# A change to a kernel

A Trainium2 kernel in raw Bass. Each change is traced through the code before it is run; then its result is given, and at the end why.

## The inputs

From the reference program:

~~~python
kernel_name = 'mk_early_fusion_d1_tok_img1024_r4_e3d413'
~~~

The reference program's inputs, by name, type and shape:

~~~text
x: float32 [32, 3, 96, 96]
txt: float32 [32, 32, 256]
L0_tok_g1: float32 [768]
L0_tok_b1: float32 [768]
L0_tok_W_mlp: float32 [768, 256]
L0_tok_b_mlp: float32 [256]
L0_tok_g2: float32 [256]
L0_tok_b2: float32 [256]
L0_attn_Wqkv: float32 [768, 256]
L0_attn_bqkv: float32 [768]
L0_attn_Wproj: float32 [256, 256]
L0_attn_bproj: float32 [256]
L0_ffn_w_gate: float32 [768, 256]
L0_ffn_w_up: float32 [768, 256]
L0_ffn_w_down: float32 [256, 768]
~~~

## The kernel

This version passes the check below. Parts that the changes do not touch are left out, as marked.

~~~python
from contextlib import ExitStack
import concourse.bass as bass
from concourse import mybir
P = 128
B, CH, IMG = 32, 3, 96
PS = 16
GRID = IMG // PS
N_IMG, N_TXT = GRID * GRID, 32
T = N_IMG + N_TXT
TOK = B * T
NT = TOK // P
D = 256
DC = D // P
PD = PS * PS * CH
KC = PD // P
HEADS, HD = 16, 16
# ... lines 17 to 20 left out
TP = HALF_B * GRID
BG = 4
NBG = B // BG
GT = BG * T
# ... lines 25 to 30 stand in the diff
MRING = 4
MAGIC = 12582912.0
MAGIC16 = MAGIC / 65536.0
NEG = -1e30
LN_EPS, TOK_EPS = 1e-5, -1e-5
f32, bf16, f16 = mybir.dt.float32, mybir.dt.bfloat16, mybir.dt.float16
ALU, ACT, AX = mybir.AluOpType, mybir.ActivationFunctionType, mybir.AxisListType
class Chain:
    def __init__(self, eng, sem):
        self.eng, self.sem, self.n, self.more = eng, sem, 0, 0
    def __call__(self, ins):
        self.n += 1
        ins.then_inc(self.sem, 1)
# ... lines 44 to 49 left out
def program(nc, x, txt, g1, b1, W_mlp, b_mlp, g2, b2, Wqkv, bqkv, Wproj, bproj, w_gate, w_up, w_down,
            scratch, out):
    ctx = ExitStack()
    with ctx:
        def sb(name, shape, dt=f32):
            return ctx.enter_context(nc.sbuf_tensor(name, shape, dt))
        sems = {}
        def sem(name):
            if name not in sems:
                sems[name] = ctx.enter_context(nc.semaphore(name))
            return sems[name]
# ... lines 61 to 67 stand in the diff
        pick = sb("pick", [KROWS, T], bf16)
        zero = sb("zero", [T, 1])
        negm = sb("negm", [T, 2, PAIRS])
# ... lines 71 to 79 stand in the diff
        rs = sb("rs", [P, 5, NT])
        mxs = sb("mxs", [P, 64])
        g1c = sb("g1c", [P, KC])
        b1c = sb("b1c", [P, KC])
        wsc = sb("wsc", [P, 3, 2, 48])
        arena = sb("arena", [P, 39936])
        def at(byte, cols, dt=f32, rows=P):
            size = {f32: 4, bf16: 2, f16: 2}[dt]
            assert byte % 4 == 0 and byte + cols * size <= 39936 * 4
            v = arena[0:rows, byte // 4:(byte + cols * size) // 4]
            return v if dt == f32 else v.bitcast(dt)
# ... lines 91 to 94 left out
        w_tokg = at(84480, KC * D).rearrange("p (k d) -> p k d", k=KC)
        b1_e = at(90624, KC * TP).rearrange("p (k t) -> p k t", k=KC)
        y = [at(92928 + 6144 * t, GRID * D, rows=TP).rearrange("p (w d) -> p w d", w=GRID) for t in (0, 1)]
        g2_b, b2_b, bmlp_b, bias_b = (at(105216 + 1024 * k, D, rows=TP) for k in range(4))
# ... lines 99 to 124 stand in the diff
        upT = at(95232, DC * HID).rearrange("p (c o) -> p c o", c=DC)
        downT = at(101376, MC * D).rearrange("p (c o) -> p c o", c=MC)
        gate = at(0, MC * TOK).rearrange("p (m n) -> p m n", m=MC)
        sig = [at(52224 + 6528 * s, MC * GT).rearrange("p (m n) -> p m n", m=MC) for s in (0, 1)]
        up = at(107520, MC * TOK).rearrange("p (m n) -> p m n", m=MC)
        ps = ctx.enter_context(nc.psum_tensor("ps", [P, 8, 512], f32))
        def ps16(bank):
            return ps[:, bank, :].bitcast(bf16)
# ... lines 133 to 136 left out
        assert len(names) <= 64
        C = {n: sc[:, k:k + 1] for k, n in enumerate(names)}
        tok_groups = [(t, w) for t in (0, 1) for w in range(GRID)]
        LN1 = [(0, 8), (8, 17)]
# ... lines 141 to 156 stand in the diff
            V.tensor_copy(x8T[:, :, P * a:P * b],
                          ps16(n % 2)[:, 0:2 * P * (b - a)].rearrange("p (c n) -> p c n", c=DC)).then_inc(
# ... lines 159 to 161 left out
        def _(sp):
# ... lines 163 to 194 left out
            def fill(hp):
                s, m, row = hp % 2, hp // 4, 32 * (hp % 4)
                for c in range(4):
                    sp.dma_start(ks[s][32 * c:32 * c + 32, :], qk[1][c % 2][row:row + 32, m, :]).then_inc(
                        sem(f"qk_filled{s}"), 16)
                    for j in (0, 1):
                        sp.dma_start(qb[s][32 * c + 16 * j:32 * c + 16 * j + 16, j, :],
                                     qk[0][c // 2][row + 16 * j:row + 16 * j + 16, m, :]).then_inc(
                            sem(f"qk_filled{s}"), 16)
            sp.wait_ge(sem("qb_zeroed"), 2)
            sp.wait_ge(sem("qk_low"), 4)
            sp.wait_ge(sem("qk_high"), 4)
            fill(0)
# ... lines 208 to 222 stand in the diff
                    sem("stored"), 16)
            sp.wait_ge(sem("stored"), 16 * NT)
        @block.gpsimd
        def _(pool):
            chain = Chain(pool, sem("pool_chain"))
            def spread(v, rows):
                return v.rearrange("(a n) -> a n", a=1).broadcast_to([rows, v.shape[0]])
            for dst, src in ((g1c[:, :], g1), (b1c[:, :], b1)):
                v = src.rearrange("(a p c) -> c p a", a=2, c=CH)
                for c in range(CH):
                    pool.dma_start(dst[:, 2 * c:2 * c + 2], v[c], allow_slow_non_contiguous=True).then_inc(sem("param_in"), 16)
            for dst, src, rows in ((bmlp_b, b_mlp, TP), (g2_b, g2, TP), (b2_b, b2, TP), (bproj_b[:, :], bproj, P)):
                pool.dma_start(dst, spread(src, rows)).then_inc(sem("param_in"), 16)
            pool.dma_start(scratch[:, N_IMG:T, :], txt).then_inc(sem("txt_stored"), 16)
# ... lines 237 to 260 stand in the diff
            chain(pool.memset(mask_k[:, :, :], 0.0))
            chain(pool.affine_select(out=mask_k[0:T, :, :], in_=mask_k[0:T, :, :], compare_op=ALU.is_ge,
                                     fill=NEG, base=0, pattern=[[0, MRING * PAIRS], [1, T]],
                                     channel_multiplier=-1))
            chain(pool.memset(pick[:, :], 0.0))
            chain(pool.affine_select(out=pick[:, :], in_=pick[:, :], compare_op=ALU.not_equal, fill=1.0,
                                     base=0, pattern=[[-1, T]], channel_multiplier=1))
# ... lines 268 to 277 stand in the diff
                    sem("w_allmax"), 1)
                pool.wait_ge(sem("w_scale"), n + 1)
                chain(pool.tensor_scalar(raw, raw, C["i" + key], MAGIC, ALU.mult, ALU.add))
                if n == 0:
# ... lines 282 to 292 stand in the diff
                pool.wait_ge(sem("blk_scale"), k + 1)
                chain(pool.tensor_tensor(t, w, wsc[:, k, 1, :].unsqueeze(2).broadcast_to([P, 48, 32]), ALU.mult))
                chain(pool.tensor_scalar(wtmp, wtmp, 1.0, MAGIC, ALU.mult, ALU.add))
                chain(pool.tensor_scalar(wtmp, wtmp, 1.0, -MAGIC, ALU.mult, ALU.add))
                pool.tensor_tensor(w, t, wsc[:, k, 0, :].unsqueeze(2).broadcast_to([P, 48, 32]), ALU.mult).then_inc(
                    sem("ffn_w"), 1)
                pool.wait_ge(sem("ffn_w"), k + 1)
            def all_max(key, ready, n):
                pool.wait_ge(sem(ready), n)
                pool.partition_all_reduce(C[key], C[key], P, bass.bass_isa.ReduceOp.absmax).then_inc(
                    sem(f"{key}_all"), 1)
# ... lines 304 to 311 stand in the diff
                m, half = n // 2, n % 2
                which, tile = m % 2, m // 2
# ... lines 314 to 330 stand in the diff
                if not (isinstance(i, int) and i == 0 and k < 2):
                    pool.wait_ge(sem("mt_done"), UNITS * i + k - 1)
                n0, r, p = negm[:, s, :], negm_r[:, s, :], negm_p[:, s, :]
                zeros = zero[:, :].broadcast_to([T, PAIRS])
                chain(pool.tensor_tensor(p[:, 0:8], n0, zeros, ALU.add))
                chain(pool.tensor_tensor(r[:, 0:8], n0, p[:, 0:8], ALU.subtract))
# ... lines 337 to 363 stand in the diff
                pool.wait_ge(sem("gate_y"), n + 1)
                g = gate[:, :, GT * n:GT * (n + 1)]
                pool.tensor_scalar(g, g, 1.0, -MAGIC, ALU.mult, ALU.add).then_inc(sem("gate_int"), 1)
# ... lines 367 to 369 left out
            for n in range(NBG):
                g = gate[:, :, GT * n:GT * (n + 1)]
                pool.tensor_scalar(g, g, C["rh"], MAGIC, ALU.mult, ALU.add).then_inc(sem("hid_y"), 1)
            all_max("am7", "p_max", 1)
        @block.scalar
        def _(act):
# ... lines 376 to 388 left out
            for g in range(12):
# ... lines 390 to 398 left out
                b0 = 2 * (g % 2)
                act.activation(xT[g % 2].rearrange("p (a k) t -> p a (k t)", a=2),
                               ps[:, b0:b0 + 2, 0:3 * TP], ACT.Copy).then_inc(sem("xT"), 1)
# ... lines 402 to 404 left out
            act.wait_ge(sem("w_T"), 1)
            act.activation(wqkvT[:, 0, :], ps16(0)[:, 0:3 * D], ACT.Copy).then_inc(sem("wqkvT"), 1)
# ... lines 407 to 413 stand in the diff
                act.wait_ge(sem("rstd"), 5 + n)
                for t in range(a, b):
                    act.activation(x1[:, t, :], h[:, t, :], ACT.Identity, bias=rs[:, 4, t:t + 1],
                                   scale=rs[:, 3, t:t + 1]).then_inc(sem("x1"), 1)
            act.wait_ge(sem("ix"), 1)
            for a, b in QUADS:
                act.activation(x1[:, a:b, :], x1[:, a:b, :], ACT.Identity, bias=C["magic"],
                               scale=C["ix"]).then_inc(sem("x1_y"), 1)
            act.wait_ge(sem("qk_scale"), 1)
            for n in range(8):
# ... lines 424 to 428 left out
                    act.wait_ge(sem("qk_high"), n - 1)
                act.activation(qk32[n % 2].rearrange("p (a n) -> p a n", a=4),
# ... lines 431 to 441 stand in the diff
                if not (isinstance(i, int) and i == 0 and k < 2):
                    act.wait_ge(sem("pv_done"), UNITS * i + k - 1)
# ... lines 444 to 461 stand in the diff
                    out_o(0, k - 1)
            with act.Fori(1, TURNS) as i:
# ... lines 464 to 481 stand in the diff
                for t in range(a, b):
                    act.activation(x2[:, t, :], h[:, t, :], ACT.Identity, bias=rs[:, 4, t:t + 1],
                                   scale=rs[:, 3, t:t + 1]).then_inc(sem("x2"), 1)
            act.wait_ge(sem("ix2"), 1)
            for n, (a, b) in enumerate(TWOS):
                act.activation(x2[:, a:b, :], x2[:, a:b, :], ACT.Identity, bias=C["magic"],
# ... lines 488 to 494 stand in the diff
                g = gate[:, :, bass.ds(GT * n, GT)]
                act.activation(g, g, ACT.Identity, bias=C["magic"], scale=C["rg"]).then_inc(sem("gate_y"), 1)
            def sigmoid(n):
# ... lines 498 to 500 left out
                act.activation(sig[n % 2], gate[:, :, GT * n:GT * (n + 1)], ACT.Sigmoid,
                               scale=C["sg"]).then_inc(sem("sigm"), 1)
# ... lines 503 to 519 left out
                act.activation(g, g, ACT.Identity, bias=C["nmagic"]).then_inc(sem("hid_int"), 1)
                act.activation(u, u, ACT.Identity, bias=C["magic"], scale=C["ru"]).then_inc(sem("up_y"), 1)
# ... lines 522 to 524 left out
                act.activation(u, u, ACT.Identity, bias=C["nmagic"]).then_inc(sem("prod_int"), 1)
        @block.vector
        def _(dve):
# ... lines 528 to 556 left out
            V.tensor_tensor(w_tokg, w_tok, g1c[:, :].unsqueeze(2).broadcast_to([P, KC, D]), ALU.mult).then_inc(
# ... lines 558 to 560 left out
            chain(V.tensor_tensor(bias_b, ps[0:TP, 6, 0:D], bmlp_b, ALU.add))
            for n, (name, raw, key) in enumerate((("wqkv_in", qkv_raw, "qkv"), ("wproj_in", proj_raw, "proj"))):
# ... lines 563 to 569 stand in the diff
                dve.wait_ge(sem("w_allmax"), n + 1)
                scale(f"am{n}", "s" + key, "i" + key, 127.0, 1e-8).then_inc(sem("w_scale"), 1)
            for k in range(3):
# ... lines 573 to 577 left out
                V.reciprocal(inv, s).then_inc(sem("blk_scale"), 1)
            def y_group(g):
# ... lines 580 to 583 left out
                ins.then_inc(sem("y_out"), 1)
# ... lines 585 to 613 left out
            V.tensor_reduce(C["am2"], mxs[:, 0:2], axis=AX.X, op=ALU.max).then_inc(sem("x1_max"), 1)
            dve.wait_ge(sem("am2_all"), 1)
            scale("am2", "sx", "ix", 127.0, 1e-8).then_inc(sem("ix"), 1)
            dve.wait_ge(sem("ix"), 1)
            chain(V.tensor_tensor(C["t0"], C["sx"], C["sqkv"], ALU.mult))
# ... lines 619 to 624 left out
            chain(V.reciprocal(C["if2"], C["t2"]))
            chain(V.tensor_tensor(C["sk"], C["t0"], C["f"], ALU.mult))
# ... lines 627 to 635 stand in the diff
                if n:
                    x8_out(dve, V, n - 1)
            x8_out(dve, V, len(QUADS) - 1)
# ... lines 639 to 648 left out
            def row_max(i, k):
# ... lines 650 to 653 left out
                V.tensor_reduce(negm[:, k % 2, :].rearrange("p (a r) -> p a r", a=2),
                                ps[0:T, b0:b0 + 2, 0:GT].rearrange("p a (r k) -> p a r k", k=T),
                                axis=AX.X, op=ALU.max, negate=True).then_inc(sem("negm"), 1)
            def place(i, k):
                dve.wait_ge(sem("mt_done"), UNITS * i + k + 1)
                if not (isinstance(i, int) and i == 0 and k < MRING):
                    dve.wait_ge(sem("st_done"), UNITS * i + k + 1 - MRING)
                r = ring(k)
                V.tensor_tensor(
# ... lines 663 to 712 stand in the diff
            V.tensor_reduce(C["am4"], mxs[:, 0:len(LN2)], axis=AX.X, op=ALU.max).then_inc(sem("x2_max"), 1)
            dve.wait_ge(sem("am4_all"), 1)
            scale("am4", "sx2", "ix2", 32767.0, 1e-12).then_inc(sem("ix2"), 1)
            for n, (a, b) in enumerate(TWOS):
                dve.wait_ge(sem("x2_T"), n + 1)
                V.tensor_scalar(x2T[:, :, P * a:P * b],
                                ps[:, n % 4, 0:2 * P * (b - a)].rearrange("p (c n) -> p c n", c=DC),
                                -MAGIC, None, ALU.add).then_inc(sem("x2T"), 1)
            def part_max(which, src, n, m):
                dve.wait_ge(sem(f"{which}_out"), 3 * n + m + 1)
                dve.wait_ge(sem("x2_max"), 1)
                V.tensor_reduce(mxs[:, bass.ds(3 * n + m, 1)], src[:, 2 * m:2 * m + 2, bass.ds(GT * n, GT)],
                                axis=AX.XY, op=ALU.max, apply_absolute_value=True).then_inc(
# ... lines 726 to 733 left out
                chain(V.tensor_scalar(C["t0"], C[mx], unit_scale, 1.0 / 32767.0, ALU.mult, ALU.mult))
                chain(V.tensor_scalar(C[s], C["t0"], 1e-12, None, ALU.max))
# ... lines 736 to 787 left out
        def _(pe):
            mm, tr = nc.tensor.matmul, nc.tensor.transpose
            pe.wait_ge(sem("ident"), 1)
# ... lines 791 to 804 left out
            ins.then_inc(sem("bias_mm"), 1)
            pe.wait_ge(sem("wtok_g"), 1)
            for g in range(12):
# ... lines 808 to 812 left out
                for k in range(KC):
                    ins = mm(ps[0:TP, 4 + g % 2, 0:D], xT[g % 2][:, k, :], w_tokg[:, k, :], start=k == 0,
                             stop=k == KC - 1)
                ins.then_inc(sem("tok_mm"), 1)
            pe.wait_ge(sem("w_int"), 1)
            for c in range(DC):
# ... lines 819 to 829 stand in the diff
                pe.wait_ge(sem("x8"), n + 1)
                if n >= 2:
                    pe.wait_ge(sem("x8T"), n - 1)
                for t in range(a, b):
                    for c in range(DC):
                        ins = tr(ps16(n % 2)[:, P * (b - a) * c + P * (t - a):P * (b - a) * c + P * (t - a + 1)],
                                 x8[:, t, P * c:P * (c + 1)], ident16[:, :])
                ins.then_inc(sem("x8_T"), 1)
            pe.wait_ge(sem("x8T"), len(QUADS))
            pe.wait_ge(sem("wprojT"), 1)
# ... lines 840 to 856 left out
                    pe.wait_ge(sem("vals"), n - 7)
# ... lines 858 to 862 left out
            pe.wait_ge(sem("vals"), B // 2)
            pe.wait_ge(sem("masks"), 1)
# ... lines 865 to 880 left out
                    pe.wait_ge(sem("rows"), UNITS * i + k)
                tr(ps16(7)[MROW:KROWS, 0:T], negm_p[:, k % 2, :], ident16[0:T, 0:T]).then_inc(
                    sem("mt_done"), 1)
            def scores_T(i, k):
                s, j0 = k // 8, GT * (k % 8)
                pe.wait_ge(sem("rows"), UNITS * i + k + 1)
                if not (isinstance(i, int) and i == 0 and k < 1):
                    pe.wait_ge(sem("probs"), UNITS * i + k)
                for a in (0, 1):
                    mm(ps[0:T, 4 + a, 0:GT], pick[:, :], mask_k[:, ring(k), GT * a:GT * (a + 1)], start=True,
                       stop=False)
                    for b in (0, 1):
                        c0 = j0 + T * (2 * a + b)
                        ins = mm(ps[0:T, 4 + a, 2 * T * b:2 * T * (b + 1)].rearrange("p (j q) -> p j q", j=2),
                                 ks[s][:, c0:c0 + T], qb[s][:, :, c0:c0 + T], start=False, stop=b == 1)
                ins.then_inc(sem("st_done"), 1)
# ... lines 897 to 911 stand in the diff
                    if lag <= k and k - lag < until:
                        f(i, k - lag)
                    elif k < lag and not isinstance(i, int):
# ... lines 915 to 922 left out
            pe.wait_ge(sem("probs"), UNITS * TURNS)
            pe.wait_ge(sem("o_out"), UNITS * TURNS)
            pe.wait_ge(sem("rows"), UNITS * TURNS)
            jobs = [(k, c, r) for k in (0, 1) for c in range(DC) for r in range(6)] + \
                   [(2, c, r) for c in range(MC) for r in range(DC)]
            for n in range(9):
                if n % 3 == 0:
                    pe.wait_ge(sem("ffn_w"), n // 3 + 1)
                if n >= 3:
                    pe.wait_ge(sem("ffnwT"), n - 2)
                for q in range(4):
                    k, c, r = jobs[4 * n + q]
# ... lines 935 to 949 stand in the diff
                if n >= 4:
                    pe.wait_ge(sem("x2T"), n - 3)
                for c in range(DC):
                    for t in range(a, b):
                        o = P * ((b - a) * c + t - a)
                        ins = tr(ps[:, n % 4, o:o + P], x2[:, t, P * c:P * (c + 1)], ident[:, :])
                ins.then_inc(sem("x2_T"), 1)
            pe.wait_ge(sem("x2T"), len(TWOS))
            pe.wait_ge(sem("ffnwT"), 9)
# ... lines 959 to 1002 left out
~~~

## The check

Each version is built for the chip and then run in the instruction-level simulator with its race detector on. The run must end, and the outputs must be finite and agree with the reference within bounds. A version can fail by a data race, a semaphore race, a deadlock, NaN or inf, wrong values, a read of memory that it has not written, or a refusal by the build. The simulator fills memory that was never written with NaN and refuses most reads of bytes that still belong to an earlier tile.

## Change 1, to the kernel above

~~~diff
--- before.py
+++ after.py
@@ -25,6 +25,8 @@
 PAIRS = 2 * BG
 UNITS = 16
 TURNS = HEADS // 4
+PIECES = 4
+VC = HD + 1
 MROW = 96
 MPARTS = 3
 KROWS = MROW + MPARTS * PAIRS
@@ -61,7 +63,7 @@
         h = sb("h", [P, NT, D])
         ffn_w = sb("ffn_w", [P, 3, 1536])
         wqkvT = sb("wqkvT", [P, DC, 3 * D], bf16)
-        wprojT = sb("wprojT", [P, TURNS, D], bf16)
+        wprojT = sb("wprojT", [P, DC, D], bf16)
         ident = sb("ident", [P, P])
         ident16 = sb("ident16", [P, P], bf16)
         bproj_b = sb("bproj_b", [P, D])
@@ -71,9 +73,6 @@
         negm_r = sb("negm_r", [T, 2, PAIRS])
         negm_p = sb("negm_p", [T, 2, MPARTS * PAIRS], bf16)
         qk_bias = sb("qk_bias", [P, 4])
-        v_bias = sb("v_bias", [P, TURNS])
-        v_sel = sb("v_sel", [P, 4])
-        v_rows = sb("v_rows", [P, 1])
         sc = sb("sc", [P, 64])
         st = sb("st", [P, NT * 6])
         mv = sb("mv", [P, NT, 2])
@@ -99,26 +98,27 @@
         qkv_raw = at(109312, 1536)
         proj_raw = at(115456, 512)
         qkv_int = at(117504, 1536, bf16).rearrange("p (r f) -> p r f", r=6)
-        proj_int = at(120576, 1024, bf16).rearrange("p (r h e) -> p r h e", r=2, e=32)
+        proj_int = at(120576, 512, bf16).rearrange("p (r f) -> p r f", r=2)
         x1 = at(0, NT * D).rearrange("p (t d) -> p t d", t=NT)
         x8 = at(18432, NT * D, bf16).rearrange("p (t d) -> p t d", t=NT)
         x8T = at(27136, DC * TOK, bf16).rearrange("p (c n) -> p c n", c=DC)
         qk32 = [at(4352 * k, 1088) for k in (0, 1)]
         qk = [[at(36864 + 8704 * (2 * a + b), 2 * TOK, f16).rearrange("p (m n) -> p m n", m=2)
                for b in (0, 1)] for a in (0, 1)]
-        vals = at(71680, B * D, rows=T).rearrange("p (b f) -> p b f", b=B)
-        qb = [at(104448 + 8704 * s, 2 * TOK, f16).rearrange("p (j n) -> p j n", j=2) for s in (0, 1)]
-        ks = [at(121856 + 4352 * s, TOK, f16) for s in (0, 1)]
-        pt = [at(130560 + 2176 * s, PAIRS * T, rows=T) for s in (0, 1)]
-        vst = at(149760, 512, rows=T).rearrange("p (s n) -> p s n", s=2)
+        vals = at(71680, B * HEADS * VC, rows=T).rearrange("p (b h e) -> p b h e", b=B, h=HEADS)
+        qb = [at(106496 + 8704 * s, 2 * TOK, f16).rearrange("p (j n) -> p j n", j=2) for s in (0, 1)]
+        ks = [at(123904 + 4352 * s, TOK, f16) for s in (0, 1)]
+        pt = [at(132608 + 2176 * s, PAIRS * T, rows=T) for s in (0, 1)]
+        rec = [at(136960 + 128 * s, 32, rows=T).rearrange("p (b j) -> p b j", j=2) for s in (0, 1)]
+        vbias_b = at(137472, D, rows=T)
         mask_q = at(151808, GT, bf16, rows=T)
         mask_k = at(152352, MRING * PAIRS * T, bf16, rows=KROWS).rearrange(
             "p (r n) -> p r n", r=MRING)
         own = at(156704, PAIRS * T, bf16)
-        ot = at(0, TURNS * TOK)
-        sums = at(134912, TOK)
+        ot = at(0, TURNS * B * 4 * VC, rows=T).rearrange("p (i b f) -> p i b f", i=TURNS, b=B)
         wtmp = at(143616, 1536)
-        o8 = at(36864, TURNS * TOK, bf16).rearrange("p (i n) -> p i n", i=TURNS)
+        oy = at(107520, B * D, rows=T).rearrange("p (c b f) -> p c b f", c=DC, b=B)
+        o8T = at(36864, DC * TOK, bf16).rearrange("p (c n) -> p c n", c=DC)
         x2 = at(54272, NT * D).rearrange("p (t d) -> p t d", t=NT)
         x2T = at(71680, DC * TOK).rearrange("p (c n) -> p c n", c=DC)
         gateT = at(89088, DC * HID).rearrange("p (c o) -> p c o", c=DC)
@@ -141,16 +141,26 @@
         LN2 = [(0, 5), (5, 9), (9, 13), (13, 17)]
         QUADS = [(0, 4), (4, 8), (8, 12), (12, 16), (16, 17)]
         TWOS = [(t, min(t + 2, NT)) for t in range(0, NT, 2)]
+        INV_AT = [(4 * p + 9) % UNITS for p in range(PIECES)]
+        SCALE_AT = [(4 * p + 10) % UNITS for p in range(PIECES)]
+        MAX_AT = [(4 * p + 12) % UNITS for p in range(PIECES)]
         def ring(k):
             return k % MRING
-        def shift_sums(sp, i):
-            sp.wait_ge(sem("o_out"), UNITS * (i + 1))
-            if i:
-                sp.wait_ge(sem("o_scaled"), i)
-            for g in range(4):
-                sp.dma_start(sums[32 * g:32 * g + 16, :],
-                             ot[32 * g + 16:32 * g + 32, TOK * i:TOK * (i + 1)]).then_inc(
-                    sem("sums_in"), 16)
+        def piece(i, p, a=0, b=HD):
+            hp, b0 = p // 2, (B // 2) * (p % 2)
+            v = ot[:, bass.ds(i, 1), b0:b0 + B // 2, 2 * VC * hp:2 * VC * (hp + 1)]
+            return v.rearrange("p i b (j e) -> p (i b) j e", e=VC)[:, :, :, a:b]
+        def piece_bias(i, p):
+            return vbias_b[:, bass.ds(4 * HD * i + 2 * HD * (p // 2), 2 * HD)].rearrange(
+                "p (j e) -> p j e", e=HD).unsqueeze(1).broadcast_to([T, B // 2, 2, HD])
+        def o_int(n, i):
+            b0, f0 = 2 * BG * n, 4 * HD * (i % 2)
+            return (ot[:, i, b0:b0 + 2 * BG, :].rearrange("p b (h e) -> p b h e", e=VC)[:, :, :, 0:HD],
+                    oy[:, i // 2, b0:b0 + 2 * BG, f0:f0 + 4 * HD].rearrange("p b (h e) -> p b h e", e=HD))
+        def o8_move(n):
+            return (o8T[:, :, GT * n:GT * (n + 1)], ps[:, 2 * (n % 2):2 * (n % 2) + 2, 0:GT])
+        def over(r):
+            return r.unsqueeze(3).broadcast_to([T, B // 2, 2, HD])
         def x8_out(dve, V, n):
             a, b = QUADS[n]
             dve.wait_ge(sem("x8_T"), n + 1)
@@ -208,15 +218,10 @@
             fill(1)
             sp.wait_ge(sem("qk_low"), 8)
             sp.wait_ge(sem("qk_high"), 8)
-            sp.wait_ge(sem("sums_set"), 1)
-            for i in range(TURNS):
-                if i:
-                    shift_sums(sp, i - 1)
+            for i in range(TURNS - 1):
                 for s in (0, 1):
-                    if i + 1 < TURNS:
-                        sp.wait_ge(sem("st_done"), UNITS * i + 8 * (s + 1))
-                        fill(2 * (i + 1) + s)
-            shift_sums(sp, TURNS - 1)
+                    sp.wait_ge(sem("st_done"), UNITS * i + 8 * (s + 1))
+                    fill(2 * (i + 1) + s)
             for t in range(NT):
                 sp.wait_ge(sem("final"), t + 1)
                 sp.dma_start(out.rearrange("b n d -> (b n) d")[P * t:P * (t + 1)], h[:, t, :]).then_inc(
@@ -237,24 +242,15 @@
             pool.dma_start(qk_bias[:, :], bqkv[0:2 * D].rearrange("(m p) -> p m", p=P),
                            allow_slow_non_contiguous=True).then_inc(
                 sem("bias_in"), 16)
-            chain(pool.memset(v_bias[:, :], 0.0))
-            for g in range(4):
-                pool.dma_start(v_bias[32 * g:32 * g + 16, :],
-                               bqkv[2 * D:3 * D].rearrange("(i g p) -> g p i", g=4, p=HD)[g],
-                               allow_slow_non_contiguous=True).then_inc(
-                    sem("bias_in"), 16)
+            pool.dma_start(vbias_b, spread(bqkv[2 * D:3 * D], T)).then_inc(sem("bias_in"), 16)
             chain(pool.memset(ident[:, :], 0.0))
             chain(pool.affine_select(out=ident[:, :], in_=ident[:, :], compare_op=ALU.not_equal, fill=1.0,
                                      base=0, pattern=[[-1, P]], channel_multiplier=1))
             pool.tensor_copy(ident16[:, :], ident[:, :]).then_inc(sem("ident"), 1)
+            chain(pool.memset(C["am3"], 0.0))
             pool.memset(C["magic"], MAGIC).then_inc(sem("consts"), 1)
             chain(pool.memset(zero[:, :], 0.0))
             pool.memset(C["nmagic"], -MAGIC).then_inc(sem("consts"), 1)
-            chain(pool.memset(v_sel[:, :], 1.0))
-            chain(pool.affine_select(out=v_sel[:, :], in_=v_sel[:, :], compare_op=ALU.is_ge, fill=0.0, base=0,
-                                     pattern=[[-32, 4]], channel_multiplier=1))
-            chain(pool.affine_select(out=v_sel[:, :], in_=v_sel[:, :], compare_op=ALU.is_ge, fill=0.0,
-                                     base=HD - 1, pattern=[[32, 4]], channel_multiplier=-1))
             chain(pool.memset(mask_q[:, :], 0.0))
             chain(pool.affine_select(out=mask_q[:, :], in_=mask_q[:, :], compare_op=ALU.is_ge, fill=NEG,
                                      base=0, pattern=[[0, BG], [-1, T]], channel_multiplier=1))
@@ -268,10 +264,12 @@
             chain(pool.memset(pick[MROW:KROWS, :], 1.0))
             chain(pool.memset(own[:, :], 0.0))
             for part in range(MPARTS):
-                chain(pool.affine_select(out=own[:, :], in_=own[:, :], compare_op=ALU.not_equal, fill=1.0,
+                ins = (pool.affine_select(out=own[:, :], in_=own[:, :], compare_op=ALU.not_equal, fill=1.0,
                                          base=-MROW - PAIRS * part, pattern=[[-1, PAIRS], [0, T]],
                                          channel_multiplier=1))
-            pool.memset(vst[:, :, :], 1.0).then_inc(sem("masks"), 1)
+                if part < MPARTS - 1:
+                    chain(ins)
+            ins.then_inc(sem("masks"), 1)
             for n, (key, raw) in enumerate((("qkv", qkv_raw), ("proj", proj_raw))):
                 pool.wait_ge(sem("w_max"), n + 1)
                 pool.partition_all_reduce(C[f"am{n}"], C[f"am{n}"], P, bass.bass_isa.ReduceOp.absmax).then_inc(
@@ -282,11 +280,8 @@
                     pool.tensor_scalar(qkv_int, raw.rearrange("p (r f) -> p r f", r=6), 1.0, -MAGIC,
                                        ALU.mult, ALU.add).then_inc(sem("w_int"), 1)
                 else:
-                    chain(pool.memset(proj_int, 0.0))
-                    for r in range(2):
-                        pool.tensor_scalar(proj_int[:, r, :, 0:HD],
-                                           raw[:, D * r:D * (r + 1)].rearrange("p (h e) -> p h e", e=HD),
-                                           1.0, -MAGIC, ALU.mult, ALU.add).then_inc(sem("w_int"), 1)
+                    pool.tensor_scalar(proj_int, raw.rearrange("p (r f) -> p r f", r=2), 1.0, -MAGIC,
+                                       ALU.mult, ALU.add).then_inc(sem("w_int"), 1)
             def ffn_weight(k):
                 w = ffn_w[:, k, :].rearrange("p (b e) -> p b e", e=32)
                 t = wtmp.rearrange("p (b e) -> p b e", e=32)
@@ -304,8 +299,11 @@
             all_max("bmx", "bias_max", 1)
             ffn_weight(0)
             ffn_weight(1)
+            ffn_weight(2)
             all_max("am2", "x1_max", 1)
             pool.wait_ge(sem("w_T"), 2)
+            pool.wait_ge(sem("h_in1"), 16)
+            pool.memset(vals[:, :, :, HD:VC], 1.0).then_inc(sem("ones"), 1)
             for s in (0, 1):
                 pool.memset(qb[s], 0.0).then_inc(sem("qb_zeroed"), 1)
             for n in range(8):
@@ -314,17 +312,6 @@
                 pool.wait_ge(sem("qk_f32"), n + 1)
                 pool.tensor_scalar(qk[which][0][:, tile, 1088 * half:1088 * (half + 1)], qk32[n % 2],
                                    1.0, 0.0, ALU.mult, ALU.add).then_inc(sem("qk_high"), 1)
-            pool.memset(sums, 1.0).then_inc(sem("sums_set"), 1)
-            def stage_values(i, k):
-                s, bg, j0 = k % 2, k % 8, 32 * (k // 8)
-                if not (isinstance(i, int) and i == 0 and k < 2):
-                    pool.wait_ge(sem("pv_done"), UNITS * i + k - 1)
-                pool.wait_ge(sem("vals"), B // 2)
-                pool.tensor_copy(
-                    vst[:, s, :].rearrange("p (b j e) -> p b j e", b=BG, j=2)[:, :, :, 0:HD],
-                    vals[:, BG * bg:BG * (bg + 1), :].rearrange("p b (t f) -> p b t f", t=TURNS)[
-                        :, :, bass.ds(i, 1), j0:j0 + 32].rearrange("p b t (j e) -> p b (t j) e", j=2)
-                ).then_inc(sem("vst_ready"), 1)
             def split_maxima(i, k):
                 s = k % 2
                 pool.wait_ge(sem("negm"), UNITS * i + k + 1)
@@ -337,27 +324,33 @@
                 chain(pool.tensor_tensor(p[:, 8:16], r[:, 0:8], zeros, ALU.add))
                 pool.tensor_tensor(p[:, 16:24], r[:, 0:8], p[:, 8:16], ALU.subtract).then_inc(
                     sem("negm_parts"), 1)
-            def scale_o(i):
-                pool.wait_ge(sem("sums_inv"), i)
-                pool.wait_ge(sem("sums_in"), 64)
-                pool.tensor_tensor(ot[:, bass.ds((i - 1) * TOK, TOK)], ot[:, bass.ds((i - 1) * TOK, TOK)],
-                                   sums, ALU.mult).then_inc(sem("o_scaled"), 1)
+            def scale_o(i, p):
+                pool.wait_ge(sem("rec"), PIECES * i + p + 1)
+                pool.wait_ge(sem("o_out"), 4)
+                o = piece(i, p)
+                pool.tensor_tensor(o, o, over(rec[p % 2]), ALU.mult).then_inc(sem("o_scaled"), 1)
+                pool.wait_ge(sem("o_scaled"), PIECES * i + p + 1)
+                pool.wait_ge(sem("bias_in"), 32)
+                pool.tensor_tensor(o, o, piece_bias(i, p), ALU.add).then_inc(sem("o_biased"), 1)
             for k in range(UNITS):
                 split_maxima(0, k)
-                if k >= 2:
-                    stage_values(0, k - 2)
+                for p in (0, 1):
+                    if k == SCALE_AT[p]:
+                        scale_o(0, p)
             with pool.Fori(1, TURNS) as i:
                 chain.enter(i, 3 * UNITS)
                 for k in range(UNITS):
                     split_maxima(i, k)
-                    stage_values(i - 1 if k < 2 else i, (k - 2) % UNITS)
-                    if k == 8:
-                        scale_o(i)
+                    for p in range(PIECES):
+                        if k == SCALE_AT[p]:
+                            scale_o(i if p < 2 else i - 1, p)
                 chain.leave(TURNS - 1, 3 * UNITS)
-            for k in (UNITS - 2, UNITS - 1):
-                stage_values(TURNS - 1, k)
-            ffn_weight(2)
-            all_max("am3", "o_max", TURNS)
+            scale_o(TURNS - 1, 2)
+            all_max("am3", "o_maxed", 1)
+            pool.wait_ge(sem("io"), 1)
+            for n in range(NBG // 2):
+                pool.tensor_scalar(o_int(n, 0)[1], o_int(n, 0)[0], C["io"][0:T], MAGIC, ALU.mult,
+                                   ALU.add).then_inc(sem("oy_pool"), 1)
             all_max("am4", "x2_max", 1)
             all_max("am5", "gate_max", 1)
             for n in range(NBG):
@@ -407,7 +400,7 @@
             act.activation(wqkvT[:, 1, :], ps16(1)[:, 0:3 * D], ACT.Copy).then_inc(sem("wqkvT"), 1)
             act.wait_ge(sem("w_T"), 2)
             act.activation(wprojT[:, :, :],
-                           ps16(2)[:, 0:1024].rearrange("p (i o) -> p i o", i=TURNS),
+                           ps16(2)[:, 0:DC * D].rearrange("p (c o) -> p c o", c=DC),
                            ACT.Copy).then_inc(sem("wprojT"), 1)
             for n, (a, b) in enumerate(LN1):
                 root(5 + n, P, a, b)
@@ -431,11 +424,12 @@
                                ps[:, 4 * (n % 2):4 * (n % 2) + 4, 0:GT], ACT.Identity,
                                bias=qk_bias[:, 2 * which + tile:2 * which + tile + 1],
                                scale=C["sk" if which else "sq"]).then_inc(sem("qk_f32"), 1)
+            act.wait_ge(sem("ones"), 1)
             for n in range(B // 2):
                 act.wait_ge(sem("v_mm"), n + 1)
-                act.activation(vals[:, 2 * n:2 * n + 2, :],
-                               ps[0:T, n % 8, :].rearrange("p (b f) -> p b f", b=2),
-                               ACT.Copy).then_inc(sem("vals"), 1)
+                act.activation(vals[:, 2 * n:2 * n + 2, :, 0:HD],
+                               ps[0:T, n % 8, :].rearrange("p (b h e) -> p b h e", b=2, e=HD),
+                               ACT.Copy, scale=C["sv"][0:T]).then_inc(sem("vals"), 1)
             def exps(i, k):
                 s = k % 2
                 act.wait_ge(sem("st_done"), UNITS * i + k + 1)
@@ -444,18 +438,13 @@
                 act.activation(pt[s].rearrange("p (a n) -> p a n", a=2), ps[0:T, 4:6, 0:GT], ACT.Exp,
                                scale=C["if2"][0:T]).then_inc(sem("probs"), 1)
             def out_o(i, k):
-                r = 64 * (k // 8)
+                hp, b0 = k // 8, BG * (k % 8)
                 act.wait_ge(sem("pv_done"), UNITS * i + k + 1)
                 act.wait_ge(sem("v_mm"), B // 2)
-                act.activation(ot[r:r + 64, bass.ds(TOK * i + GT * (k % 8), GT)], ps[r:r + 64, 6, 0:GT],
-                               ACT.Copy).then_inc(sem("o_out"), 1)
-            def bias_o(i, a=0, b=TOK):
-                act.wait_ge(sem("o_scaled"), i)
-                act.wait_ge(sem("bias_in"), 80)
-                act.activation(ot[:, bass.ds((i - 1) * TOK + a, b - a)],
-                               ot[:, bass.ds((i - 1) * TOK + a, b - a)], ACT.Identity,
-                               bias=v_bias[:, bass.ds(i - 1, 1)], scale=C["sv"]).then_inc(sem("o_biased"), 1)
-            act.wait_ge(sem("bias_in"), 80)
+                act.activation(
+                    ot[:, bass.ds(i, 1), b0:b0 + BG, 2 * VC * hp:2 * VC * (hp + 1)].rearrange("p i b f -> p (i b) f"),
+                    ps[0:T, 6 + k % 2, 0:PAIRS * VC].rearrange("p (b f) -> p b f", b=BG),
+                    ACT.Copy).then_inc(sem("o_out"), 1)
             for k in range(UNITS):
                 exps(0, k)
                 if k:
@@ -464,18 +453,22 @@
                 for k in range(UNITS):
                     exps(i, k)
                     out_o(i - 1 if k == 0 else i, (k - 1) % UNITS)
-                    if k == 13:
-                        bias_o(i)
             out_o(TURNS - 1, UNITS - 1)
-            bias_o(TURNS)
-            act.wait_ge(sem("io"), 1)
-            for n, (a, b) in enumerate(QUADS):
-                o = ot.rearrange("p (i n) -> p i n", i=TURNS)[:, :, P * a:P * b]
-                act.activation(o, o, ACT.Identity, bias=C["magic"], scale=C["io"]).then_inc(sem("o_y"), 1)
             for n in range(9):
                 act.wait_ge(sem("ffnw_mm"), n + 1)
                 act.activation((gateT, upT, downT)[n // 3].rearrange("p c o -> p (c o)")[
                     :, 512 * (n % 3):512 * (n % 3 + 1)], ps[:, 4 + n % 3, :], ACT.Copy).then_inc(sem("ffnwT"), 1)
+            act.wait_ge(sem("io"), 1)
+            def o8_act(n):
+                act.wait_ge(sem("o8_T"), n + 1)
+                act.activation(o8_move(n)[0], o8_move(n)[1], ACT.Identity, bias=C["nmagic"]).then_inc(
+                    sem("o8_act"), 1)
+            for n in range(NBG // 2):
+                act.activation(o_int(n, 1)[1], o_int(n, 1)[0], ACT.Identity, bias=C["magic"][0:T],
+                               scale=C["io"][0:T]).then_inc(sem("oy_act"), 1)
+                if n:
+                    o8_act(2 * n - 1)
+            o8_act(NBG - 1)
             for n, (a, b) in enumerate(LN2):
                 root(7 + n, P, a, b)
                 act.wait_ge(sem("rstd"), 7 + n)
@@ -488,7 +481,7 @@
                                scale=C["ix2"]).then_inc(sem("x2_y"), 1)
             def out_ffn(which, dst, n, m, first):
                 act.wait_ge(sem(f"{which}_mm"), 3 * n + m + 1)
-                act.wait_ge(sem("o8"), len(QUADS))
+                act.wait_ge(sem("o8_T"), NBG)
                 act.activation(dst[:, 2 * m:2 * m + 2, bass.ds(GT * n, GT)], ps[:, 2 * m:2 * m + 2, 0:GT],
                                ACT.Copy).then_inc(sem(f"{which}_out"), 1)
             def gate_y(n):
@@ -563,7 +556,7 @@
                 dve.wait_ge(sem(name), 16)
                 V.tensor_reduce(C[f"am{n}"], raw, axis=AX.X, op=ALU.max, apply_absolute_value=True).then_inc(
                     sem("w_max"), 1)
-            dve.wait_ge(sem("bias_in"), 80)
+            dve.wait_ge(sem("bias_in"), 32)
             V.tensor_reduce(C["bmx"], qk_bias[:, :], axis=AX.X, op=ALU.max, apply_absolute_value=True).then_inc(
                 sem("bias_max"), 1)
             for n, key in enumerate(("qkv", "proj")):
@@ -627,9 +620,7 @@
             chain(V.tensor_scalar(C["sq"], C["sk"], 1.0 / HD ** 0.5, None, ALU.mult))
             chain(V.tensor_scalar(qk_bias[:, 0:2], qk_bias[:, 0:2], C["f"], 1.0 / HD ** 0.5, ALU.mult, ALU.mult))
             chain(V.tensor_scalar(qk_bias[:, 2:4], qk_bias[:, 2:4], C["f"], None, ALU.mult))
-            dve.wait_ge(sem("masks"), 1)
-            chain(V.tensor_reduce(v_rows[:, :], v_sel[:, :], axis=AX.X, op=ALU.add))
-            V.tensor_tensor(C["sv"], C["t0"], v_rows[:, :], ALU.mult).then_inc(sem("qk_scale"), 1)
+            V.tensor_tensor(C["sv"], C["sx"], C["sqkv"], ALU.mult).then_inc(sem("qk_scale"), 1)
             for n, (a, b) in enumerate(QUADS):
                 dve.wait_ge(sem("x1_y"), n + 1)
                 V.tensor_scalar(x8[:, a:b, :], x1[:, a:b, :], -MAGIC, None, ALU.add).then_inc(sem("x8"), 1)
@@ -663,50 +654,67 @@
                     mask_k[MROW:KROWS, r, :].rearrange("p (r q) -> p r q", q=T),
                     ps16(7)[MROW:KROWS, 0:T].unsqueeze(1).broadcast_to([MPARTS * PAIRS, PAIRS, T]),
                     own[MROW:KROWS, :].rearrange("p (r q) -> p r q", q=T), ALU.mult).then_inc(sem("rows"), 1)
-            def sums_inv(i):
-                dve.wait_ge(sem("sums_in"), 64 * i)
-                V.reciprocal(sums, sums).then_inc(sem("sums_inv"), 1)
-            def o_max(i):
-                dve.wait_ge(sem("o_biased"), i)
+            def sums_inv(i, p):
+                dve.wait_ge(sem("o_out"), UNITS * i + 4 * (p + 1))
+                if not (isinstance(i, int) and i == 0 and p < 2):
+                    dve.wait_ge(sem("o_scaled"), PIECES * i + p - 1)
+                V.reciprocal(rec[p % 2].unsqueeze(3), piece(i, p, HD, VC)).then_inc(sem("rec"), 1)
+            def o_max(i, p):
+                dve.wait_ge(sem("o_biased"), PIECES * i + p + 1)
                 dve.wait_ge(sem("x1_max"), 1)
-                V.tensor_reduce(mxs[:, bass.ds(i - 1, 1)], ot[:, bass.ds((i - 1) * TOK, TOK)], axis=AX.X,
+                V.tensor_reduce(mxs[0:T, bass.ds(PIECES * i + p, 1)], piece(i, p), axis=AX.XYZ,
                                 op=ALU.max, apply_absolute_value=True).then_inc(sem("o_max"), 1)
             for k in range(UNITS):
                 row_max(0, k)
                 if k:
                     place(0, k - 1)
+                for p in (0, 1):
+                    if k == INV_AT[p]:
+                        sums_inv(0, p)
+                if k == MAX_AT[0]:
+                    o_max(0, 0)
             with dve.Fori(1, TURNS) as i:
                 for k in range(UNITS):
                     row_max(i, k)
                     place(i - 1 if k == 0 else i, (k - 1) % UNITS)
-                    if k == 6:
-                        sums_inv(i)
-                    if k == 15:
-                        o_max(i)
+                    for p in range(PIECES):
+                        if k == INV_AT[p]:
+                            sums_inv(i if p < 2 else i - 1, p)
+                        if k == MAX_AT[p]:
+                            o_max(i if p < 1 else i - 1, p)
             place(TURNS - 1, UNITS - 1)
-            dve.wait_ge(sem("sums_in"), 64 * TURNS)
-            last = ot[:, (TURNS - 1) * TOK:TURNS * TOK]
-            V.reciprocal(sums, sums).then_inc(sem("sums_inv"), 1)
-            dve.wait_ge(sem("sums_inv"), TURNS)
-            V.tensor_tensor(last, last, sums, ALU.mult).then_inc(sem("o_scaled"), 1)
-            dve.wait_ge(sem("o_biased"), TURNS)
-            chain(V.tensor_reduce(mxs[:, TURNS - 1:TURNS], last, axis=AX.X, op=ALU.max,
-                                  apply_absolute_value=True))
-            dve.wait_ge(sem("o_max"), TURNS - 1)
-            V.tensor_reduce(C["am3"], mxs[:, 0:TURNS], axis=AX.X, op=ALU.max).then_inc(sem("o_max"), 1)
+            n, (i, p) = PIECES * TURNS, (TURNS - 1, PIECES - 1)
+            sums_inv(i, 2)
+            o_max(i, 1)
+            sums_inv(i, p)
+            dve.wait_ge(sem("rec"), n)
+            o = piece(i, p)
+            dve.wait_ge(sem("o_biased"), n - 1)
+            V.tensor_tensor(o, o, over(rec[p % 2]), ALU.mult).then_inc(sem("o_scaled"), 1)
+            dve.wait_ge(sem("o_scaled"), n)
+            V.tensor_tensor(o, o, piece_bias(i, p), ALU.add).then_inc(sem("o_biased"), 1)
+            o_max(i, 2)
+            o_max(i, p)
+            dve.wait_ge(sem("o_max"), n)
+            V.tensor_reduce(C["am3"][0:T], mxs[0:T, 0:n], axis=AX.X, op=ALU.max).then_inc(sem("o_maxed"), 1)
             dve.wait_ge(sem("am3_all"), 1)
             scale("am3", "so", "io", 127.0, 1e-8).then_inc(sem("io"), 1)
             dve.wait_ge(sem("io"), 1)
+            def o8_dve(n):
+                dve.wait_ge(sem("o8_T"), n + 1)
+                V.tensor_scalar(*o8_move(n), -MAGIC, None, ALU.add).then_inc(sem("o8_dve"), 1)
+            for n in range(NBG // 2):
+                for i in (2, 3):
+                    V.tensor_scalar(o_int(n, i)[1], o_int(n, i)[0], C["io"][0:T], MAGIC, ALU.mult,
+                                    ALU.add).then_inc(sem("oy_dve"), 1)
+                if n:
+                    o8_dve(2 * n - 2)
+            o8_dve(NBG - 2)
             chain(V.tensor_tensor(C["sop"], C["so"], C["sproj"], ALU.mult))
-            otv = ot.rearrange("p (i n) -> p i n", i=TURNS)
-            for n, (a, b) in enumerate(QUADS):
-                dve.wait_ge(sem("o_y"), n + 1)
-                V.tensor_scalar(o8[:, :, P * a:P * b], otv[:, :, P * a:P * b], -MAGIC, None, ALU.add).then_inc(
-                    sem("o8"), 1)
             for n, (a, b) in enumerate(LN2):
                 for t in range(a, b):
                     dve.wait_ge(sem("proj_mm"), t + 1)
-                    V.scalar_tensor_tensor(h[:, t, :], ps[:, t % 4, 0:D], C["sop"], h[:, t, :], ALU.mult,
+                    V.scalar_tensor_tensor(h[:, t, :], ps[:, 4 + t % 4, 0:D], C["sop"], h[:, t, :], ALU.mult,
                                            ALU.add).then_inc(sem("h2"), 1)
                 dve.wait_ge(sem("h2"), b)
                 layer_norm(n, 7, a, b, "x2", x2, n)
@@ -819,11 +827,11 @@
                 for r in range(6):
                     ins = tr(ps16(c)[:, P * r:P * (r + 1)], qkv_int[:, r, P * c:P * (c + 1)], ident16[:, :])
             ins.then_inc(sem("w_T"), 1)
-            pe.wait_ge(sem("w_int"), 3)
-            for i in range(TURNS):
+            pe.wait_ge(sem("w_int"), 2)
+            for c in range(DC):
                 for r in range(2):
-                    ins = tr(ps16(2)[:, D * i + P * r:D * i + P * (r + 1)],
-                             proj_int[:, r, 4 * i:4 * i + 4, :].rearrange("p h e -> p (h e)"), ident16[:, :])
+                    ins = tr(ps16(2)[:, D * c + P * r:D * c + P * (r + 1)], proj_int[:, r, P * c:P * (c + 1)],
+                             ident16[:, :])
             ins.then_inc(sem("w_T"), 1)
             pe.wait_ge(sem("wqkvT"), 2)
             for n, (a, b) in enumerate(QUADS):
@@ -897,15 +905,14 @@
             def values(i, k):
                 hp = k // 8
                 pe.wait_ge(sem("probs"), UNITS * i + k + 1)
-                pe.wait_ge(sem("vst_ready"), UNITS * i + k + 1)
-                if not (isinstance(i, int) and i == 0 and k < 1):
-                    pe.wait_ge(sem("o_out"), UNITS * i + k)
+                if not (isinstance(i, int) and i == 0 and k < 2):
+                    pe.wait_ge(sem("o_out"), UNITS * i + k - 1)
                 for b in range(BG):
                     for j in (0, 1):
                         r = 2 * b + j
-                        ins = mm(ps[32 * (2 * hp + j):32 * (2 * hp + j) + 32, 6, T * b:T * (b + 1)],
-                                 vst[:, k % 2, 32 * r:32 * r + 32], pt[k % 2][:, T * r:T * (r + 1)],
-                                 start=True, stop=True)
+                        ins = mm(ps[0:T, 6 + k % 2, VC * r:VC * (r + 1)], pt[k % 2][:, T * r:T * (r + 1)],
+                                 vals[:, BG * (k % 8) + b, bass.ds(4 * i + 2 * hp + j, 1), :].rearrange(
+                                     "p h e -> p (h e)"), start=True, stop=True)
                 ins.then_inc(sem("pv_done"), 1)
             def step(i, k, until=UNITS):
                 for f, lag in ((scores, 0), (maxima, 1), (scores_T, 3), (values, 4)):
@@ -935,15 +942,32 @@
                     w = ffn_w[:, k, :].rearrange("p (r f) -> p r f", r=DC if k == 2 else 6)
                     ins = tr(ps[:, 4 + n % 3, P * q:P * (q + 1)], w[:, r, P * c:P * (c + 1)], ident[:, :])
                 ins.then_inc(sem("ffnw_mm"), 1)
-            for n, (a, b) in enumerate(QUADS):
-                pe.wait_ge(sem("o8"), n + 1)
-                for t in range(a, b):
+            pe.wait_ge(sem("ffnwT"), 9)
+            t = 0
+            for n in range(NBG + 1):
+                if n < NBG:
+                    if n % 2 == 0:
+                        pe.wait_ge(sem("oy_act"), n // 2 + 1)
+                        pe.wait_ge(sem("oy_pool"), n // 2 + 1)
+                        pe.wait_ge(sem("oy_dve"), n + 2)
+                    if n >= 2:
+                        pe.wait_ge(sem(("o8_dve", "o8_act")[n % 2]), n // 2)
+                    for c in range(DC):
+                        for b in range(BG):
+                            ins = tr(ps[:, 2 * (n % 2) + c, T * b:T * (b + 1)],
+                                     oy[:, c, BG * n + b, :], ident[0:T, 0:T])
+                    ins.then_inc(sem("o8_T"), 1)
+                if n:
+                    pe.wait_ge(sem(("o8_act", "o8_dve")[n % 2]), (n + 1) // 2)
+                while n and t < NT and P * (t + 1) <= GT * n:
                     if t >= 4:
                         pe.wait_ge(sem("h2"), t - 3)
-                    for i in range(TURNS):
-                        ins = mm(ps[:, t % 4, 0:D], o8[:, i, P * t:P * (t + 1)], wprojT[:, i, :], start=i == 0,
-                                 stop=i == TURNS - 1)
+                    for c in range(DC):
+                        ins = mm(ps[:, 4 + t % 4, 0:D], o8T[:, c, P * t:P * (t + 1)], wprojT[:, c, :],
+                                 start=c == 0, stop=c == DC - 1)
                     ins.then_inc(sem("proj_mm"), 1)
+                    t += 1
+            assert t == NT
             pe.wait_ge(sem("h2"), NT)
             for n, (a, b) in enumerate(TWOS):
                 pe.wait_ge(sem("x2_y"), n + 1)
~~~

### Trace

1. Hunks in order.
   - Constants: adds PIECES=4, VC=17.
   - wprojT becomes [P, 2, 256]; v_bias, v_sel and v_rows go.
   - Arena: vals gains a 17th column; qb, ks and pt move; rec, vbias_b and oy are new; ot is token-major; o8T replaces o8; sums and vst go.
   - Helpers: piece, piece_bias, o_int, o8_move, over, and INV_AT, SCALE_AT, MAX_AT.
   - SP: the sums DMAs go; fills run for three turns.
   - Pool: bias DMAs change, am3 is cleared, masks is rewired, proj_int shrinks, ffn_weight(2) moves up, a ones memset appears, stage_values goes, scale_o works per piece, oy is partly written.
   - ACT: vals scaled by sv, out_o on banks 6 and 7, oy and o8T shares, and the ffnw copies.
   - DVE: sums_inv and o_max per piece, epilogue, o8_dve, h2 from banks 4..7.
   - PE: proj transposes, values, and a merged o8/proj loop.

2. Sizes. T=36+32=68, TOK=2176, NT=17, GT=272, NBG=8. vals: 71680+32·16·17·4=106496, exactly where qb starts. qb ends at 123904, ks at 132608, pt at 136960, rec at 137216, vbias_b at 137472..138496. oy spans 107520..140288, under wtmp at 143616. ot takes 34816 bytes from 0, short of 36864. No overlap among buffers live together in the loop. oy covers vbias_b, but oy is written only after `io`, and `io` follows every bias add.

3. The ones memset covers bytes of y, w_tokg and b1_e. Can it land early? It waits `h_in1` 16 and `w_T` 2, and PE reaches the latter after all token matmuls. The SP lines that increment `h_in1` are left out. ACT waits `ones` before it fills columns 0..15, and PE waits `vals` 16 before the first values, so both halves are written before being read.

4. Removed waits. `dve.wait_ge(sem("masks"), 1)` goes while place still reads own. place waits `mt_done`, and PE waits `masks` before its first maxima; covered. `bias_in` now totals 16+16=32, matching the printed waits of 32. sv is sx·sqkv; sx is covered by the `ix` wait, and ACT reads sv after `qk_scale`. Rows 68..127 of am3 are cleared by the chained memset.

5. Values on PSUM. Unit k writes `ps[0:T, 6 + k % 2, ...]`, 8·17=136 columns, with lhsT [68,68] and rhs [68,17]. Reuse of a bank after two units waits `o_out` 16i+k-1, so unit k-2 has been evacuated. Bank 7 also holds the maxima transpose at partitions 96..119. The Trainium skill's PSUM page says that a 68-partition write reaches quadrants 0 to 2 only, and that different quadrants of one bank may be accessed at once. The transpose sits in quadrant 3, so no conflict follows.

6. Pieces. Piece p covers units 4p..4p+3; INV_AT is 9,13,1,5; SCALE_AT is 10,14,2,6; MAX_AT is 12,0,4,8.
   - First trip: DVE at k=9 waits `o_out` 4; out_o(0,3) needs values(3), issued in PE step 7, already behind scores(9). Pool at k=10 waits `rec` 1. DVE at k=12 waits `o_biased` 1. No cycle.
   - Middle, turn 1: piece (0,2) at DVE k=1 waits `o_out` 12 and `o_scaled` 1; (1,0) at k=9 waits `o_scaled` 3, given by Pool at k=2.
   - Last: Pool scales (3,2) for 15; DVE waits `o_biased` 15, then raises `o_scaled` to 16 itself. The increments from two engines are ordered.
   - Shapes: piece [68,16,2,16], over(rec) and piece_bias the same.

7. oy. o_int gives [68,8,4,16] on both sides; turns 0, 1 and 2/3 go to Pool, ACT and DVE. PE at even n waits `oy_dve` n+2: 2, 4, 6, 8, against two increments per DVE trip. These close.

8. The merged PE loop. Transposes go to banks 0..3, proj to banks 4..7. Each trip n≥1 then runs `while n and t < NT and P * (t + 1) <= GT * n`.
   - n=0: `o8_T` becomes 1.
   - n=1: `o8_T` 2; waits `o8_dve` 1; limit 272: t=0, 1.
   - n=2: waits `o8_dve` 1, `o8_T` 3; waits `o8_act` 1; limit 544: t=2, 3.
   - n=3: waits `o8_act` 1, `o8_T` 4; waits `o8_dve` 2; limit 816: t=4 needs 640, so it is taken.
   
   At t=4 stands `if t >= 4: pe.wait_ge(sem("h2"), t - 3)`, a wait for `h2` 1. Can DVE reach that increment?

9. DVE order after `io`: n=0 oy; n=1 oy, o8_dve(0) (`o8_T` 1); n=2 oy, o8_dve(2) (`o8_T` 3); n=3 oy, o8_dve(4), which is `dve.wait_ge(sem("o8_T"), 5)`; then o8_dve(6), waiting for 7. Only afterwards comes the LN2 loop with `scalar_tensor_tensor(...).then_inc(sem("h2"), 1)`. PE has given `o8_T` 4 and will give the fifth only on trip n=4, after its `h2` wait. DVE waits on PE for 5, PE waits on DVE for `h2` 1.

10. Could something else free it? `h2` is incremented once per tile in the printed code, and its total is used as NT by `pe.wait_ge(sem("h2"), NT)`, so an early increment elsewhere would break that count. ACT's o8_act(3) needs only `o8_T` 4 and passes, then o8_act(5) waits for 6; ACT raises neither semaphore. Pool only waits on `x2_max` by then. Tiles 0 to 3 are already in PSUM, but DVE is in-order and cannot jump to them.

11. Weighing. The arena, pieces, PSUM quadrants and counts close on printed lines. The circle at t=4 in PE trip n=3 depends on no timing: every schedule reaches it. The register-indexed vals operand on PE is a lesser build uncertainty. The forecast is a deadlock between PE and DVE, found when the run stops progressing.

Verdict before the run: it deadlocks (chance of passing: 3 in 100).

### Result

The version deadlocked.

~~~text
DeadlockException: Deadlock detected!
simulate(): machine quiescent with 41 timeline(s) still parked — deadlock:
  core 0 I-1445: parked on SemWait { wait: SyncWait { sync_type: semaphore, id: 187, ant_name: Some("o8_T"), wait_mode: sem_ge_imm, wait_value: Some(6), wait_reg: None }, receive_overhead_ns: 8 }
  core 0 I-199: parked on SemWait { wait: SyncWait { sync_type: semaphore, id: 119, ant_name: Some("final"), wait_mode: sem_ge_imm, wait_value: Some(1), wait_reg: None }, receive_overhead_ns: 0 }
  core 0 I-2546: parked on SemWait { wait: SyncWait { sync_type: semaphore, id: 187, ant_name: Some("o8_T"), wait_mode: sem_ge_imm, wait_value: Some(5), wait_reg: None }, receive_overhead_ns: 7 }
[cut]
~~~

## Trying a fix

Steps 8 to 10 find this circle. The wait for `o8_T` 5 is `o8_dve(4)`; the wait for 6 is ACT's `o8_act(5)`, and `final` 1 is SP's. PE must hold back tiles from 4 on until every transpose is issued; tiles 0 to 3 need no `h2`.

~~~diff
--- before.py
+++ after.py
@@ -960,5 +960,5 @@
                 if n:
                     pe.wait_ge(sem(("o8_act", "o8_dve")[n % 2]), (n + 1) // 2)
-                while n and t < NT and P * (t + 1) <= GT * n:
+                while n and t < NT and (t < 4 or n == NBG) and P * (t + 1) <= GT * n:
                     if t >= 4:
                         pe.wait_ge(sem("h2"), t - 3)
~~~

Trips 1 and 2 still take tiles 0 to 3. Trip 8 takes 4 to 16, since 128·17 = 272·8, after `o8_T` 8, `o8_dve` 4 and `o8_act` 4. DVE then reaches `h2` without needing PE, and banks 4 to 7 alternate by `h2`. No bytes or counts change. The remaining risk is a second fault in the epilogue or wrong values that the deadlock hid. Chance of passing: 85 in 100.

The patched version passed the check.

The run confirms that the patch cures the fault; the patched version was not run on a chip. It gives up the overlap of tiles 4 to 11 with the later transposes. "DVE then reaches `h2` without needing PE" is false: `o8_dve(6)` waits for `o8_T` 7, and the addition waits for `proj_mm` 1. "PE must hold back tiles from 4 on" is too strong: DVE's `h2` additions could instead be placed between its `o8_dve` calls.

## Why change 1 failed

The deciding rule comes from the code, joined with the Trainium skill's strict FIFO for VectorE: a wait blocks everything behind it in its queue. Before the change, DVE's `o8` conversions waited only for ACT's `o_y`, so DVE could pass them all and reach its `h2` additions with no further transposes from PE; each addition then waited for its `proj_mm`. The printed part of the message shows DVE's and ACT's waits; PE's wait for `h2` 1 is not in it and follows from the code. The skill's page on debugging hangs lists unsatisfiable waits as a cause, so a chip would hang too (not run).

The trace in hindsight. The forecast was right, and steps 8 and 9 decided it; step 10's ACT order is borne out by the message. Step 6 has one phrase the wrong way round: values(3), issued in PE step 7, stands ahead of scores(9) in PE's queue, not behind it, and that is why no cycle arises there. Step 3 leans on left-out SP lines for `h_in1`, as it said; the run got past that wait, so the count is reached. The deadlock alone settles nothing about the pieces' values, but the patched version keeps their code unchanged and passed. The run also settles that the build accepted the register-indexed `vals` operand, step 11's doubt. No second fault showed.

To carry over. When a change interleaves a producer loop with a consumer that reuses PSUM banks, run both in-order queues to each trip where the reuse wait binds, and check that the other queue can get to the releasing increment using only what this queue has issued before that wait, including what it needs through a third queue.
